# A change to a kernel

A Trainium2 kernel in Tile. Each change is traced through the code before it is run; then its result is given, and at the end why.

## The inputs

From the reference program:

~~~python
kernel_name = 'mk_gnn_preln_d4_gnn_r16_1c521f'
~~~

The reference program's inputs, by name, type and shape:

~~~text
x: float32 [3125, 256]
src: int32 [103125]
dst: int32 [103125]
edge_attr_18: float32 [103125, 18]
edge_attr_64: float32 [103125, 64]
edge_type_8: int32 [103125]
edge_weight: float32 [103125]
L0_gnn_Wqkv: float32 [256, 512]
L0_gnn_bqkv: float32 [512]
L0_gnn_Wk_rpe: float32 [18, 128]
L0_gnn_bk_rpe: float32 [128]
L0_gnn_Wq_rpe: float32 [18, 128]
L0_gnn_bq_rpe: float32 [128]
L1_gnn_Wq: float32 [256, 256]
L1_gnn_bq: float32 [256]
L1_gnn_Wk: float32 [256, 256]
L1_gnn_bk: float32 [256]
L1_gnn_Wv: float32 [256, 256]
L1_gnn_bv: float32 [256]
L1_gnn_We: float32 [64, 32]
L1_gnn_be: float32 [32]
L1_gnn_Wo: float32 [256, 256]
L1_gnn_bo: float32 [256]
L1_gnn_ln1_g: float32 [256]
L1_gnn_ln1_b: float32 [256]
L1_gnn_ln2_g: float32 [256]
L1_gnn_ln2_b: float32 [256]
L1_gnn_W1: float32 [256, 1024]
L1_gnn_b1: float32 [1024]
L1_gnn_W2: float32 [1024, 256]
L1_gnn_b2: float32 [256]
L1_gnn_alpha: float32 [1]
L1_gnn_beta: float32 [1]
L2_gnn_weight: float32 [8, 256, 256]
L2_gnn_gamma: float32 [256]
L2_gnn_beta: float32 [256]
L3_gnn_W: float32 [256, 256]
L3_gnn_attn_l: float32 [4, 64]
L3_gnn_attn_r: float32 [4, 64]
L3_gnn_bias: float32 [256]
~~~

## The kernel

This version passes the check below. Parts that the changes do not touch are left out, as marked.

~~~python
import numpy as np
import concourse.bacc as bacc
import concourse.bass as bass
import concourse.tile as tile
from concourse import mybir
from concourse.bass_utils import run_bass_kernel_spmd
F32 = mybir.dt.float32
F32R = mybir.dt.float32r
BF16 = mybir.dt.bfloat16
I32 = mybir.dt.int32
I16 = mybir.dt.int16
AF = mybir.ActivationFunctionType
OP = mybir.AluOpType
AX = mybir.AxisListType
PSUM = bass.MemoryType.PSUM
# ... lines 16 to 18 left out
CT = 34
CAP = 128 * CT
EP = E + CAP
# ... lines 22 to 24 left out
RW = 400
def run(steps):
    while True:
# ... lines 28 to 34 left out
    def add(self, steps, first=False):
        self.steps.insert(0 if first else len(self.steps), steps)
# ... lines 37 to 40 left out
class Gnn:
    def __init__(self, tc, I, O):
        self.tc, self.nc, self.I, self.O = tc, tc.nc, I, O
        self.behind = []
    def pool(self, name, bufs, space=None):
        return (self.tc.tile_pool(name=name, bufs=bufs, space=space) if space
                else self.tc.tile_pool(name=name, bufs=bufs))
    def rstd(self, pool, mv, P=NB, tag=""):
# ... lines 49 to 54 left out
        yield from self.pause(3)
# ... lines 56 to 58 left out
    def pause(self, n):
        for _ in range(n):
            yield
# ... lines 62 to 72 left out
    def transpose(self, pool, ps, x, name, gb=None, tag="tp"):
# ... lines 74 to 77 left out
        yield from self.pause(2)
        t = pool.tile([128, 2, NB], F32, name=name)
        if gb is None:
            nc.scalar.copy(t, p)
# ... lines 82 to 90 left out
    def split(self, hilo, x):
        nc = self.nc
        nc.scalar.copy(hilo[:, 0], x)
        nc.vector.tensor_sub(hilo[:, 1], x, hilo[:, 0].bitcast(F32))
    def split3(self, pool, parts, x, scale=1.0):
# ... lines 96 to 99 left out
        nc.scalar.copy(parts[:, 1], r)
# ... lines 101 to 111 left out
    def run(self, upto=4):
        tc, nc = self.tc, self.nc
        with self.pool("const", 1) as self.c, self.pool("dram", 1, DRAM) as self.d:
            self.constants()
            self.memory()
            with (self.pool("pa", 1) as a, self.pool("pw", 2) as w, self.pool("tl", 3) as l,
                  self.pool("pps", 1, PSUM) as ps, self.pool("pp", 2, PSUM) as pp):
# ... lines 119 to 193 left out
    def offset(self, row, b, eng=None):
        eng = eng or self.nc.sync
        if len(self.behind) > 1 and eng is self.nc.sync:
            with self.tc.issue_after(self.behind[-2].ins):
                return eng.value_load(row[0:1, b:b + 1], min_val=0, max_val=E)
        return eng.value_load(row[0:1, b:b + 1], min_val=0, max_val=E)
# ... lines 200 to 203 left out
    def prologue(self, a, w, ps):
        tc, nc, I = self.tc, self.nc, self.I
# ... lines 206 to 232 left out
        for b in range(B):
            eng = nc.sync if b % 2 else nc.scalar
            win = bass.ds(self.offset(self.rp_dst, b, eng), CAP)
# ... lines 236 to 248 left out
        G = 31
# ... lines 250 to 291 left out
        for k, rp, bd in ((1, self.rp_dst, self.BD), (2, self.rp_src, self.BS)):
            cn = a.tile([1, B], F32, name="cn%d" % k)
            nc.vector.tensor_sub(cn, rp[:, 1:], rp[:, :B])
            nc.vector.tensor_scalar(cn, cn, CAP + 0.5, 0.0, op0=OP.is_gt, op1=OP.add,
# ... lines 296 to 318 left out
        nc.sync.dma_start(self.SPAN.rearrange("b p k -> p b k"), sp)
        z = a.tile([128, RW], F32, name="z")
        nc.vector.memset(z, 0.0)
        for t in range(CT):
            nc.scalar.dma_start(self.R[E + t * 128:E + (t + 1) * 128], z)
        src, dst, rel = (meta[:, :, :, k] for k in range(3))
        dl = a.tile(sh, F32, name="dl")
        nc.vector.tensor_sub(dl, dst, self.iota_n[:, :B, None].to_broadcast(sh))
        bad = a.tile(sh, F32, name="bad")
        b2 = a.tile(sh, F32, name="b2")
        nc.vector.tensor_scalar(b2, dl, 0.0, None, op0=OP.is_lt)
        nc.vector.scalar_tensor_tensor(bad, dl, NB - 0.5, b2, op0=OP.is_gt, op1=OP.add)
        chi = a.tile(sh, I32, name="chi")
        nc.vector.tensor_scalar(chi, src, -62.0, 1.0 / NB, op0=OP.add, op1=OP.mult)
        chb = a.tile(sh, BF16, name="chb")
        nc.vector.tensor_copy(chb, chi)
        clo = a.tile(sh, F32, name="clo")
        nc.vector.scalar_tensor_tensor(clo, chi, -float(NB), src, op0=OP.mult, op1=OP.add)
        nc.vector.scalar_tensor_tensor(clo, bad, 1000.0, clo, op0=OP.mult, op1=OP.add)
        clb = a.tile(sh, BF16, name="clb")
        nc.vector.tensor_copy(clb, clo)
        nc.vector.tensor_scalar_mul(bad, bad, float(1 << 20))
        si = a.tile(sh, I32, name="si")
        nc.vector.tensor_copy(si, src)
        ix = a.tile(sh, I32, name="ix")
        nc.vector.scalar_tensor_tensor(ix, src, 8.0, rel, op0=OP.mult, op1=OP.add)
        for d, t in ((self.srcD, si), (self.ixD, ix), (self.ewD, ew), (self.dlD, dl), (self.hiD, chb),
                     (self.loD, clb), (self.badD, bad)):
            nc.sync.dma_start(d, t)
        for nm, t, r in (("r0", dl, self.DLR), ("r1", clo, self.LOR)):
            q = a.tile([CT, B, 128], BF16, name=nm)
            for b0 in range(0, B, 4):
                n = min(4, B - b0)
                p = ps.tile([CT, 4, 128], F32, name="pr")
                for i in range(n):
                    nc.tensor.transpose(p[:, i], t[:, b0 + i], self.ident)
                nc.scalar.copy(q[:, b0:b0 + n], p[:, :n])
            nc.sync.dma_start(r.rearrange("b t p -> t b p"), q)
    def l0_tables(self, a, l, pp):
        nc, I = self.nc, self.I
        w0 = a.tile([128, 2, 512], F32, name="w0")
        self.load_w(w0, I["L0_gnn_Wqkv"])
        b0 = a.tile([1, 512], F32, name="b0")
        nc.sync.dma_start(b0, I["L0_gnn_bqkv"].rearrange("(o n) -> o n", o=1))
        for b in range(B):
            sl = slice(b * NB, (b + 1) * NB)
            x = l.tile([NB, D], F32, name="x")
            nc.sync.dma_start(x, I["x"][sl])
            h = l.tile([NB, D], F32, name="h")
            run(self.norm(l, x, h, AF.Relu))
            hT = run(self.transpose(l, pp, h, "hT"))
            p = pp.tile([NB, 512], F32, name="p")
            nc.tensor.matmul(p, lhsT=self.ones[0:1, :NB], rhs=b0, start=True, stop=False)
            for k in range(2):
                nc.tensor.matmul(p, lhsT=hT[:, k], rhs=w0[:, k], start=False, stop=k == 1)
            kv2 = l.tile([NB, 2, 384], F32R, name="kv2")
            self.split(kv2, p[:, 128:])
            q3 = l.tile([NB, 3, 128], BF16, name="q3")
            self.split3(l, q3, p[:, :128], 8.0 ** -0.5)
            nc.sync.dma_start(self.T0kv[sl], kv2.bitcast(F32))
            nc.scalar.dma_start(self.T0q[sl], q3)
    def rows_of(self, pool, rows, b, t0, t1, name):
        r = pool.tile([NB, (t1 - t0) * 128], BF16, name=name)
        self.nc.sync.dma_start(r, bass.AP(tensor=rows.tensor, offset=rows.offset + (b * CT + t0) * 128,
                                          ap=[[0, NB], [1, (t1 - t0) * 128]]))
        return r
    def onehot_edges(self, eng, o, ids, t0, t1):
        n = t1 - t0
        eng.tensor_tensor(
            o, ids[:, t0:t1, None].to_broadcast([128, n, NB]),
            self.iota_f[:, None, :NB].to_broadcast([128, n, NB]), op=OP.is_equal)
        return o
    def onehot_act(self, pool, neg, t0, t1, name):
        nc = self.nc
        o = pool.tile([128, t1 - t0, NB], F32, name=name)
        for t in range(t0, t1):
            nc.scalar.activation(o[:, t - t0], self.iota_f[:, :NB], AF.Abs, bias=neg[:, t:t + 1])
        nc.scalar.activation(o, o, AF.Relu, bias=self.ones[:, 0:1], scale=-1.0)
        return o
    def l0_edges(self):
# ... lines 399 to 405 stand in the diff
            rp2 = c.tile([128, 2, 256], F32R, name="rp2")
            zr = c.tile([128, 512], F32, name="zr")
            nc.vector.memset(zr, 0.0)
            nc.vector.tensor_copy(rp2.rearrange("p k n -> p (k n)"), zr)
            nc.vector.tensor_copy(rp2[0:19, 0], rpe)
            nc.vector.tensor_copy(rp2[32:51, 0], rpe)
            nc.vector.tensor_sub(rp2[0:19, 1], rpe, rp2[0:19, 0].bitcast(F32))
            nc.vector.tensor_sub(rp2[32:51, 1], rpe, rp2[0:19, 0].bitcast(F32))
            eas = [c.tile([128, CAP], F32R, name="eas%d" % i) for i in range(2)]
# ... lines 415 to 426 stand in the diff
            mask = c.tile([128, 128], BF16, name="mask")
            nc.vector.tensor_scalar(mask, self.iota_f, self.iota_p, -2.0, op0=OP.is_le, op1=OP.mult)
            nit = c.tile([128, NB, CT], BF16, name="nit")
            nc.gpsimd.iota(nit, pattern=[[1, NB], [0, CT]], base=0, channel_multiplier=0,
                           allow_small_or_imprecise_dtypes=True)
            lo = self.keep(c, self.loD, BF16, "lo")
            hi = self.keep(c, self.hiD, BF16, "hi")
            bad = self.keep(c, self.badD, F32, "bad")
            kvs, ohls, poss, Xs, hot, ps_, rows, m2s, wins, active = {}, {}, {}, {}, {}, {}, {}, {}, {}, Active()
            def load(b, what):
                if b >= B:
                    return
                if b not in wins:
                    wins[b] = bass.ds(nc.sync.value_load(self.rp_dst[0:1, b:b + 1], min_val=0, max_val=E), CAP)
                if what == "ids":
                    ohls[b] = self.rows_of(c, self.LOR, b, 0, CT, "ohl")
                elif what == "features":
                    for k in range(2):
                        nc.sync.dma_start(eas[b % 2][32 * k:32 * k + 19].bitcast(F32), self.EAS[k][:, wins[b]])
                elif what == "nodes":
# ... lines 447 to 453 stand in the diff
                    h = slice(i * CAP // 2, (i + 1) * CAP // 2)
                    nc.vector.tensor_scalar(ohl[:, h], ohl[:, h], self.iota_p[:NB], None, op0=OP.is_equal)
                    yield
                oh = w.tile([128, B, CT], BF16, name="oh")
                nc.vector.tensor_tensor(oh, hi[:, b, None].to_broadcast([128, B, CT]), nit[:, :B], op=OP.is_equal)
                yield
                m2 = m2s[b] = c.tile([128, 2, CT, B], F32, name="m2")
                active.add(earlier(b, oh))
                ol = c.tile([128, NB, CT], BF16, name="ol")
                for i in range(5):
                    h = slice(i * B, (i + 1) * B)
                    nc.vector.tensor_tensor(ol[:, h], lo[:, b, None].to_broadcast([128, B, CT]), nit[:, h],
                                            op=OP.is_equal)
                    yield
                Xn = c.tile([NB, B, CT + 1], F32, name="Xn")
                for g in range(2):
                    p = ps1.tile([128, 17, B], F32, name="sm", bufs=2)
                    for u in range(17):
                        t = g * 17 + u
                        nc.tensor.matmul(p[:NB, u], lhsT=ol[:, :, t], rhs=oh[:, :, t], start=True, stop=True)
                        if u % 6 == 5:
                            yield
                    yield from self.pause(2)
                    nc.scalar.copy(Xn[:, :, 1 + g * 17:18 + g * 17].rearrange("p h t -> p t h"), p[:NB])
                nc.vector.tensor_copy(Xn[:, :, 0], Xs[b - 1][:, :, CT] if b else self.S0)
                yield
                X = Xs[b] = w.tile([NB, B, CT + 1], F32, name="X")
                f = "p h t -> p (h t)"
                nc.vector.tensor_tensor_scan(X.rearrange(f), keep[:NB].rearrange(f), Xn.rearrange(f), 0.0,
                                             op0=OP.mult, op1=OP.add)
                yield from self.pause(2)
                Xp = w.tile([NB, 2, B, CT + 1], BF16, name="Xs")
                nc.scalar.copy(Xp[:, 0], X)
                yield from self.pause(2)
                nc.vector.tensor_sub(Xp[:, 1], X, Xp[:, 0])
                yield from self.pause(2)
                for g in range(2):
                    p = ps1.tile([128, 17, B], F32, name="sm", bufs=2)
                    for u in range(17):
                        t = g * 17 + u
# ... lines 494 to 500 stand in the diff
                                         oh[:, :, g * 17:(g + 1) * 17].rearrange("p h t -> p t h"))
# ... lines 502 to 507 stand in the diff
                    yield
                nc.vector.tensor_add(rk[:, 0], rk[:, 0], rk[:, 1])
                yield
                poss[b] = w.tile([128, CT], I32, name="pos")
                nc.vector.tensor_add(poss[b], rk[:, 0], bad[:, b])
            def earlier(b, oh):
                ohl, m2 = ohls[b], m2s[b]
                last = None
                for t0 in range(0, CT, 4):
                    n = min(4, CT - t0)
                    p = ps1.tile([128, 4, 128], F32, name="eq")
                    for i in range(n):
                        o = ohl[:, (t0 + i) * 128:(t0 + i + 1) * 128]
                        nc.tensor.matmul(p[:, i], lhsT=o, rhs=o, start=True, stop=False)
                        nc.tensor.matmul(p[:, i], lhsT=self.identb, rhs=mask, start=False, stop=True)
                    if last:
                        nc.vector.tensor_mul(*last)
# ... lines 525 to 531 stand in the diff
                    last = (m2[:, 0, t0:t0 + n], q[:, :n], oh[:, :, t0:t0 + n].rearrange("p h t -> p t h"))
# ... lines 533 to 548 stand in the diff
                if g % 4 == 0:
                    n = min(8, CT - 2 * g) * 128
                    if part == 0:
                        hot[k] = self.rows_of(w3, self.DLR, b, 2 * g, 2 * g + n // 128, "ohr")
                    else:
                        oht = w3.tile([NB, n], F32R, name="oht")
                        nc.vector.tensor_scalar(oht, hot[k], self.iota_p[:NB], None, op0=OP.is_equal)
                        hot[k] = oht
            def project(k, u, part):
                b, g = divmod(k, G)
                if u == 0 and part == 0:
                    ps_[k] = ps.tile([128, 2, 512], F32, name="p")
                p, t = ps_[k], 2 * g + u
                if part == 0:
                    for h in range(2):
                        nc.tensor.matmul(p[:, u, 0:256], lhsT=eas[b % 2][:, t::CT], rhs=rp2[:, h], start=h == 0,
                                         stop=False, skip_group_check=True)
                else:
                    i = t % 8 * 128
                    for h in range(2):
                        nc.tensor.matmul(p[:, u, 128:512], lhsT=hot[k - g % 4][:, i:i + 128], rhs=kvs[b][:, h],
                                         start=False, stop=h == 1, skip_group_check=True)
            def row(k, part):
                if part == 0:
                    rows[k] = [rw.tile([128, 2, RW], F32, name="row")]
                    nc.scalar.copy(rows[k][0][:, :, 0:384], ps_[k][:, :, 128:512])
                elif part == 1:
                    rows[k].append(w.tile([128, 2, 128], F32, name="qk"))
                    nc.vector.tensor_mul(rows[k][1], ps_.pop(k)[:, :, 0:128], rows[k][0][:, :, 0:128])
                else:
                    nc.vector.reduce_sum(rows[k][0][:, :, 384:400],
                                         rows[k][1].rearrange("p t (h d) -> p t h d", h=16), axis=AX.X)
            def scatter(k, u):
                b, g = divmod(k, G)
                t = 2 * g + u
                i = nc.gpsimd.indirect_dma_start(
                    out=self.R, out_offset=bass.IndirectOffsetOnAxis(ap=poss[b][:, t:t + 1], axis=0),
                    in_=rows[k][0][:, u], in_offset=None, bounds_check=E - 1, oob_is_err=False)
                if k or u:
                    tc.declare_no_dep(i.ins, group="scatter", reason="the rows are distinct")
                tc.add_to_no_dep_group("scatter", i.ins)
            for what in ("ids", "more"):
                load(0, what)
            K = B * G
            k = -G
            while k < K:
                if k % G == 0 and k // G + 1 < B:
                    b = k // G + 1
                    load(b, "nodes")
                    load(b, "features")
                    active.add(places(b))
                    active.add(features(b))
                for i in range(3):
                    if i == 0:
                        if 0 <= k + 6 < K:
                            onehot(k + 6, 0)
                    if i == 1 and 0 <= k + 4 < K:
                        onehot(k + 4, 1)
# ... lines 607 to 614 stand in the diff
                k += 1
    def seg_masks(self, w, ps, ids, H):
        nc = self.nc
        d = w.tile([128, CT + 1], F32, name="d")
        nc.vector.memset(d[:, 0:CT + 1:CT], -BIG)
        dt = w.tile([128, CT - 1], F32, name="dt")
        nc.vector.tensor_tensor(dt, ids[:, 1:], ids[:, :-1], op=OP.not_equal)
        yield
        nc.vector.tensor_scalar_mul(d[:, 1:CT], dt, -BIG)
        yield
        nf = w.tile([128, H, CT], F32, name="nf")
        nc.scalar.copy(nf, d[:, None, 0:CT].to_broadcast([128, H, CT]))
        nb = w.tile([128, H, CT], F32, name="nb")
        nc.scalar.copy(nb, d[:, None, 1:CT + 1].to_broadcast([128, H, CT]))
        p = ps.tile([H, 2, 128], F32, name="sp")
        nc.tensor.transpose(p[:, 0], ids[:, 0:1].to_broadcast([128, H]), self.ident)
        nc.tensor.transpose(p[:, 1], ids[:, CT - 1:CT].to_broadcast([128, H]), self.ident)
        yield from self.pause(3)
        si = w.tile([H, 128, 2], F32, name="si")
        nc.scalar.copy(si, p.rearrange("h k p -> h p k"))
        si = si.rearrange("h p k -> h (p k)")
        yield from self.pause(3)
        e = w.tile([H, 257], F32, name="e")
        nc.vector.memset(e[:, 0:257:256], -BIG)
        et = w.tile([H, 255], F32, name="et")
        nc.vector.tensor_tensor(et, si[:, 1:], si[:, :-1], op=OP.not_equal)
        yield
        nc.vector.tensor_scalar_mul(e[:, 1:256], et, -BIG)
        return nf, nb, e
    def seg_shift(self, w, ps, sc, masks, H):
        nc = self.nc
        nf, nb, e = masks
        def scan(name, neg, x, back, shape):
            o = w.tile(shape, F32, name=name)
            f = "p a b -> p (a b)"
            of, nf_, xf = ((t.rearrange(f) if len(t.shape) == 3 else t) for t in (o, neg, x))
            if back:
                of, nf_, xf = of[:, ::-1], nf_[:, ::-1], xf[:, ::-1]
            nc.vector.tensor_tensor_scan(of, nf_, xf, -BIG, op0=OP.add, op1=OP.max)
            return o
        s3 = [128, H, CT]
        F = scan("F", nf, sc, False, s3)
        yield
        G = scan("G", nb, F, True, s3)
        yield
        p = ps.tile([H, 2, 128], F32, name="sp")
        nc.tensor.transpose(p[:, 0], G[:, :, 0], self.ident)
        nc.tensor.transpose(p[:, 1], G[:, :, CT - 1], self.ident)
        yield from self.pause(3)
        q = w.tile([H, 128, 2], F32, name="q2")
        nc.scalar.copy(q, p.rearrange("h k p -> h p k"))
        yield from self.pause(3)
        F2 = scan("F2", e[:, 0:256], q, False, [H, 256])
        yield
        G2 = scan("G2", e[:, 1:257], F2, True, [H, 256])
        yield
        g2 = G2.rearrange("h (p k) -> h k p", k=2)
        r = ps.tile([128, 2, H], F32, name="sp")
        for k in range(2):
            nc.tensor.transpose(r[:, k], g2[:, k], self.ident[:H, :H])
        yield from self.pause(3)
        nc.scalar.copy(G[:, :, 0:CT:CT - 1], r.rearrange("p k h -> p h k"))
        yield
        F = scan("F", nf, G, False, s3)
        yield
        G = scan("G", nb, F, True, s3)
        yield
        nc.vector.tensor_sub(sc, sc, G)
    def l0_attend(self):
        tc, nc, I = self.tc, self.nc, self.I
        GS = [(t, min(t + 4, CT)) for t in range(0, CT, 4)]
        OTHER = (4, 8)
        G, K = len(GS), B * len(GS)
        with (self.pool("a1", 1) as a1, self.pool("aw", 2) as w, self.pool("ao", 4) as ohp,
              self.pool("ak", 5) as kp, self.pool("av", 19) as vp, self.pool("as", 1) as sg, self.pool("af", 1) as f,
              self.pool("aq", 3, PSUM) as pq, self.pool("ap", 1, PSUM) as ps, tc.manual_schedule()):
            ic = a1.tile([NB, CT, 128], F32, name="ic")
            nc.gpsimd.iota(ic, pattern=[[1, CT], [CT, 128]], base=0, channel_multiplier=0,
                           allow_small_or_imprecise_dtypes=True)
            nmid = a1.tile([NB, B], F32, name="nmid")
            nc.vector.tensor_scalar_mul(nmid, self.mid, -1.0)
            blocks, ks, vs, hot, qs, ms, masks, active = {}, {}, {}, {}, {}, {}, {}, Active()
            def load(k):
                b, g = divmod(k, G)
                if g == 0:
                    v = nc.sync.value_load(self.rp_src[0:1, b:b + 1], min_val=0, max_val=E)
                    q = w.tile([NB, 3, 128], BF16, name="q", bufs=3)
                    nc.sync.dma_start(q, self.T0q[b * NB:(b + 1) * NB])
                    blocks[b] = [self.R[bass.ds(v, CAP)].rearrange("(p t) c -> p t c", p=128), q]
                win = blocks[b][0][:, GS[g][0]:GS[g][1]]
                n = GS[g][1] - GS[g][0]
                ks[k] = kp.tile([128, n, 128], F32, name="k")
                nc.sync.dma_start(ks[k], win[:, :, 0:128])
                vs[k] = vp.tile([128, n, 272], F32, name="v")
                nc.sync.dma_start(vs[k], win[:, :, 128:RW])
# ... lines 710 to 785 left out
                def add(g, u):
                    t = GS[g][0] + u
                    if t == 0:
                        agg.append(ps.tile([NB, 272], F32, name="agg"))
                    if t < GS[g][1]:
                        nc.tensor.matmul(agg[0], lhsT=ohs[g][:, u], rhs=vs[b * G + g][:, u], start=t == 0,
                                         stop=t == CT - 1)
# ... lines 793 to 805 left out
            while k < K or active.steps:
                if k == 0:
                    self.l1_weights(a1)
                if 0 <= k + 5 < K:
                    load(k + 5)
                for i in range(5):
                    if i == 0 and 0 <= k + 4 < K:
                        onehot(k + 4, 0)
                    if i == 1 and 0 <= k + 3 < K:
                        onehot(k + 3, 1)
                    if i < 4 and 0 <= k + 2 < K:
                        expand(k + 2, i)
                    if i == 2 and 0 <= k + 1 < K:
                        score(k + 1, 0)
                    if i == 3 and 0 <= k < K:
                        score(k, 1)
                    if i == 4:
                        if (k + 2) % G == G - 1 and 0 <= k + 2 < K:
                            active.add(before((k + 2) // G))
                        if 0 < k <= K:
# ... lines 826 to 833 left out
        nc, I = self.nc, self.I
# ... lines 835 to 840 left out
    def l0_finish(self, w, ps, agg, sl, x=None):
        nc, I = self.nc, self.I
# ... lines 843 to 864 left out
        yield from self.pause(2)
        gT = yield from self.transpose(w, ps, g, "gT", self.ln1)
        yield from self.pause(2)
        p = ps.tile([NB, 512], F32, name="fp")
        yield from self.project(p, gT, self.w1, 256, 768)
        yield from self.pause(3)
# ... lines 871 to 878 left out
        yield from self.pause(2)
# ... lines 880 to 885 left out
        nc.scalar.copy(q2[:, 0], y)
        yield from self.pause(2)
        nc.vector.tensor_sub(q2[:, 1], y, q2[:, 0].bitcast(F32))
        nc.sync.dma_start(self.T1q[sl], q2.bitcast(F32))
    def l1(self):
        tc, nc, I = self.tc, self.nc, self.I
# ... lines 892 to 894 left out
        G = CT // 2
        with (self.pool("b1", 1) as a1, self.pool("bw", 2) as w, self.pool("bo", 5) as ohp,
              self.pool("bf", 1) as f, self.pool("bs", 1) as sg,
              self.pool("bq", 3, PSUM) as pq, self.pool("bp", 1, PSUM) as ps, tc.manual_schedule()):
# ... lines 899 to 904 left out
            def load(b):
                ew = w.tile([128, CT], F32, name="ew", bufs=3)
                nc.sync.dma_start(ew, self.ewD[:, b])
                ids = w.tile([128, CT], F32, name="ids", bufs=3)
                nc.sync.dma_start(ids, self.dlD[:, b])
                q = w.tile([NB, 2, D], F32R, name="q")
                nc.sync.dma_start(q.bitcast(F32), self.T1q[b * NB:(b + 1) * NB])
                ep = w.tile([128, CT, 32], F32, name="ep")
                nc.sync.dma_start(ep, self.EPD[b])
                neg = w.tile([128, CT], F32, name="neg")
                sc = w.tile([128, 8, CT], F32, name="sc")
                blocks[b] = ew, ids, q, ep, neg, sc
# ... lines 917 to 938 left out
            def score(k, part):
                b, g = divmod(k, G)
                t0 = 2 * g
                ep, sc = blocks[b][3], blocks[b][5]
# ... lines 943 to 945 left out
                if part == 0:
                    nc.vector.tensor_add(k4, k4, ep[:, t0:t0 + 2, None].to_broadcast([128, 2, 8, 32]))
# ... lines 948 to 973 left out
                def add(g):
                    v, oh = vs.pop(g), ohs.pop(g)
                    for u in range(2):
                        nc.tensor.matmul(agg, lhsT=oh[:, u], rhs=v[:, u], start=g + u == 0, stop=g == G - 1 and u == 1)
# ... lines 978 to 988 left out
            def finish(agg, b):
                sl = slice(b * NB, (b + 1) * NB)
                yield from self.pause(2)
                x = yield from self.l1_finish(f, ps, agg, sl, min(WAIT, 1 + 8 * (B - 1 - b)))
                active.add(self.l2_table(f, ps, sl, x))
            K = B * G
            masks, active = {}, Active()
            k = -6
            while k < K or active.steps:
                if k == 0:
                    self.l1_finish_weights(a1)
                if k == -6:
                    load(0)
                elif (k + 10) % G == 0 and 0 < (k + 10) // G < B:
                    load((k + 10) // G)
                if 0 <= k + 6 < K and k % 2 == 0:
                    onehot(k + 6)
                for u in range(2):
                    if 0 <= k + 4 < K:
                        gather(k + 4, u)
                    if u == 0 and 0 <= k + 3 < K:
                        expand(k + 3)
                    if 0 <= k + 1 - u < K:
                        score(k + 1 - u, u)
                    active.advance()
                if 0 <= k - 1 < K:
# ... lines 1015 to 1022 left out
        nc, I = self.nc, self.I
# ... lines 1024 to 1042 left out
    def l1_finish(self, w, ps, agg, sl, wait=1):
# ... lines 1044 to 1053 left out
        yield from self.pause(wait)
# ... lines 1055 to 1062 left out
        yield from self.pause(4)
# ... lines 1064 to 1094 left out
        yield from self.pause(3)
# ... lines 1096 to 1103 left out
    def l2_table(self, w, ps, sl, x):
# ... lines 1105 to 1107 left out
        yield from self.pause(2)
# ... lines 1109 to 1111 left out
        for j in range(4):
# ... lines 1113 to 1116 left out
            yield from self.pause(2)
            y = w.tile([NB, 2, D], F32, name="y", bufs=2)
            nc.scalar.copy(y, p)
            nc.sync.dma_start(T2[sl, 2 * j:2 * j + 2], y)
    def l2(self):
        tc, nc, I = self.tc, self.nc, self.I
        with (self.pool("c1", 1) as a1, self.pool("cg", 24) as gp, self.pool("coh", 3) as ohp,
              self.pool("cw", 3) as w, self.pool("cp", 2, PSUM) as ps, self.pool("cq", 1, PSUM) as pq):
            ix = self.keep(a1, self.ixD, I32, "ix")
            dl = self.keep(a1, self.dlD, F32, "dl")
            for b in range(B):
# ... lines 1128 to 1139 left out
                nc.scalar.copy(s, agg)
                nc.sync.dma_start(self.AGG[sl], s)
            self.l2_finish(a1, w, ps, pq)
    def l2_finish(self, a1, w, ps, pq):
        nc, I = self.nc, self.I
# ... lines 1145 to 1168 left out
        for i in range(2):
# ... lines 1170 to 1173 left out
            nc.scalar.copy(sb[:, i], p)
        for b in range(B):
# ... lines 1176 to 1189 left out
            nc.scalar.copy(f[:, 0:D], p)
# ... lines 1191 to 1202 left out
    def l3(self):
        tc, nc, I = self.tc, self.nc, self.I
        with (self.pool("d1", 1) as a1, self.pool("dg", 3) as gp, self.pool("do", 4) as ohp,
              self.pool("dw", 2) as w, self.pool("dp", 2, PSUM) as ps):
# ... lines 1207 to 1256 left out
    def general(self):
        tc, nc, I = self.tc, self.nc, self.I
        with (self.pool("g1", 1) as c, self.pool("gw", 1) as w,
              self.pool("gp", 1, PSUM) as ps):
# ... lines 1261 to 1267 left out
        for H, dv, bounds, tile_, finish, weights in (
# ... lines 1269 to 1272 left out
            with (self.pool("g1", 1) as c, self.pool("gw", 1) as w, self.pool("gf", 1) as f,
                  self.pool("gp", 1, PSUM) as ps):
# ... lines 1275 to 1307 left out
            if not H:
                with self.pool("g1", 1) as c, self.pool("gw", 2) as w, self.pool("gp", 1, PSUM) as ps:
                    self.l2_finish(c, w, ps, ps)
    def g_setup(self, c):
# ... lines 1312 to 1314 left out
        self.We = c.tile([65, 32], F32, name="We")
        nc.sync.dma_start(self.We, self.I["We"])
# ... lines 1317 to 1341 left out
    def g_transpose(self, w, ps, x, K, dt, name):
        p = ps.tile([128, 128], F32, name="t")
        self.nc.tensor.transpose(p[:K], x, self.ident)
        t = w.tile([K, 128], dt, name=name)
        self.nc.scalar.copy(t, p[:K])
# ... lines 1347 to 1361 left out
    def g_l0_edges(self, w, ps, b, j, S):
# ... lines 1363 to 1401 left out
        row = w.tile([128, RW], F32, name="row")
        nc.scalar.copy(row[:, 0:256], a)
# ... lines 1404 to 1406 left out
        nc.vector.tensor_copy(qp, row[:, 0:128])
        nc.vector.tensor_add(row[:, 0:128], row[:, 128:256], kv[:, 0:128])
        nc.vector.tensor_copy(row[:, 128:384], kv[:, 128:384])
        nc.vector.tensor_mul(qp, qp, row[:, 0:128])
        nc.vector.reduce_sum(row[:, 384:400], qp.rearrange("p (h d) -> p h d", h=16), axis=AX.X)
        nc.gpsimd.indirect_dma_start(
            out=self.R, out_offset=bass.IndirectOffsetOnAxis(ap=pos[:, 0:1], axis=0),
            in_=row, in_offset=None, bounds_check=E - 1, oob_is_err=False)
    def g_l0_tile(self, w, ps, b, j):
# ... lines 1416 to 1430 left out
        nc.scalar.copy(oh, p[:, :NB])
# ... lines 1432 to 1443 left out
    def g_l1_tile(self, w, ps, b, j):
# ... lines 1445 to 1448 left out
        nc.sync.dma_start(ea, self.I["ea64"][:, bass.ds(j * 128, 128)])
        ew = w.tile([128, 1], F32, name="ew")
        nc.sync.dma_start(ew, self.I["ew"][bass.ds(j * 128, 128)].rearrange("(p o) -> p o", o=1))
        ep = ps.tile([128, 32], F32, name="a")
        nc.tensor.matmul(ep, lhsT=ea, rhs=self.We, start=True, stop=True)
# ... lines 1454 to 1456 left out
        nc.vector.tensor_add(k3, k3, ep[:, None].to_broadcast([128, 8, 32]))
# ... lines 1458 to 1496 left out
def host(inputs):
    a = {k: np.asarray(v) for k, v in inputs.items()}
    def edges(x, fill):
        return np.concatenate([x, np.full((CAP,) + x.shape[1:], fill, x.dtype)])
# ... lines 1501 to 1503 left out
    r = {"x": a["x"],
# ... lines 1505 to 1507 left out
         "ea18": cols(a["edge_attr_18"]), "ea64": cols(a["edge_attr_64"]),
# ... lines 1509 to 1511 left out
         "We": np.concatenate([a["L1_gnn_We"], a["L1_gnn_be"][None]])}
# ... lines 1513 to 1520 left out
    I = {k: nc.dram_tensor(k, v.shape, mybir.dt.from_np(v.dtype), kind="ExternalInput").ap()
         for k, v in arrays.items()}
# ... lines 1523 to 1526 left out
~~~

## The check

Each version is built for the chip and then run in the instruction-level simulator with its race detector on. The run must end, and the outputs must be finite and agree with the reference within bounds. A version can fail by a data race, a semaphore race, a deadlock, NaN or inf, wrong values, a read of memory that it has not written, or a refusal by the build. The simulator fills memory that was never written with NaN and refuses most reads of bytes that still belong to an earlier tile. Tile gives a tile its slot at its first write; tiles of one tag take their slots in the order in which the code first writes them, while other ready work may be reordered; a deadlock over slots is found when the kernel is built.

## Change 1, to the kernel above

~~~diff
--- before.py
+++ after.py
@@ -399,7 +399,7 @@
         tc, nc, I = self.tc, self.nc, self.I
         G = CT // 2
         with (self.pool("e0", 1) as c, self.pool("ew", 2) as w, self.pool("er", 3) as w3,
-              self.pool("erow", 6) as rw, self.pool("eps", 2, PSUM) as ps, self.pool("eps1", 1, PSUM) as ps1,
+              self.pool("erow", 9) as rw, self.pool("eps", 2, PSUM) as ps, self.pool("eps1", 1, PSUM) as ps1,
               tc.manual_schedule()):
             rpe = c.tile([19, 256], F32, name="rpe")
             nc.sync.dma_start(rpe, I["rpe"])
@@ -415,12 +415,9 @@
             for e in eas:
                 nc.vector.tensor_copy(e.rearrange("p (a n) -> p a n", n=256),
                                       zr[:, None, :256].to_broadcast([128, 17, 256]))
-            e64 = c.tile([128, CAP], F32, name="e64")
-            nc.gpsimd.memset(e64[64:128], 0.0)
-            We = c.tile([128, 4, 32], F32, name="We")
-            nc.vector.memset(We, 0.0)
-            for h in range(4):
-                nc.sync.dma_start(We[0:65, h], I["We"])
+            e64 = [c.tile([65, CAP], F32, name="e64%d" % i) for i in range(2)]
+            We = c.tile([65, 32], F32, name="We")
+            nc.sync.dma_start(We, I["We"])
             keep = c.tile([128, B, CT + 1], F32, name="keep")
             nc.vector.memset(keep, 1.0)
             nc.vector.memset(keep[:, :, 0], 0.0)
@@ -447,7 +444,7 @@
                     kvs[b] = w.tile([NB, 2, 384], F32R, name="kv")
                     nc.sync.dma_start(kvs[b].bitcast(F32), self.T0kv[b * NB:(b + 1) * NB])
                 else:
-                    nc.sync.dma_start(e64[0:65], I["ea64"][:, wins[b]])
+                    nc.sync.dma_start(e64[b % 2], I["ea64"][:, wins[b]])
             def places(b):
                 ohl = ohls[b]
                 for i in range(2):
@@ -494,7 +491,7 @@
                         o = ohl[:, t * 128:(t + 1) * 128]
                         for k in range(2):
                             nc.tensor.matmul(p[:, u], lhsT=o, rhs=Xp[:, k, :, t], start=k == 0, stop=k == 1)
-                        if u % 4 == 3:
+                        if u % 3 == 2:
                             yield
                     yield from self.pause(1)
                     nc.vector.tensor_mul(m2[:, 1, g * 17:(g + 1) * 17], p,
@@ -502,6 +499,7 @@
                     if g:
                         load(b + 1, "ids")
                     yield
+                yield from self.pause(3)
                 rk = w.tile([128, 2, CT], F32, name="rk")
                 for k in range(2):
                     nc.vector.reduce_sum(rk[:, k], m2[:, k], axis=AX.X)
@@ -525,7 +523,7 @@
                     yield
                     m = w3.tile([128, 4, 128], BF16, name="m")
                     nc.scalar.activation(m[:, :n], p[:, :n], AF.Relu)
-                    yield from self.pause(2)
+                    yield from self.pause(3)
                     q = ps1.tile([128, 17, B], F32, name="sm", bufs=2)
                     for i in range(n):
                         nc.tensor.matmul(q[:, i], lhsT=m[:, i], rhs=oh[:, :, t0 + i], start=True, stop=True)
@@ -533,16 +531,16 @@
                 yield
                 nc.vector.tensor_mul(*last)
             def features(b):
+                load(b + 1, "more")
                 ep = w.tile([128, CT, 32], F32, name="ep")
                 for t0 in range(0, CT, 4):
                     n = min(4, CT - t0)
-                    p = ps1.tile([128, 4, 128], F32, name="ep")
+                    p = ps1.tile([128, 4, 32], F32, name="ep")
                     for i in range(n):
-                        nc.tensor.matmul(p[:, i], lhsT=e64[:, t0 + i::CT], rhs=We, start=True, stop=True)
+                        nc.tensor.matmul(p[:, i], lhsT=e64[b % 2][:, t0 + i::CT], rhs=We, start=True, stop=True)
+                    yield from self.pause(3)
+                    nc.scalar.copy(ep[:, t0:t0 + n], p[:, :n])
                     yield from self.pause(2)
-                    nc.scalar.copy(ep[:, t0:t0 + n], p[:, :n, 0:32])
-                    yield from self.pause(2)
-                load(b + 1, "more")
                 nc.sync.dma_start(self.EPD[b], ep)
             def onehot(k, part):
                 b, g = divmod(k, G)
@@ -607,8 +605,8 @@
                     if 0 <= k + 2 < K:
                         for j in range(i * 4 // 3, (i + 1) * 4 // 3):
                             project(k + 2, j // 2, j % 2)
-                    if 0 <= k + 1 < K:
-                        row(k + 1, i)
+                    if 0 <= k + 1 - (i == 0) < K:
+                        row(k + 1 - (i == 0), (i + 2) % 3)
                     if 0 <= k and i < 2:
                         scatter(k, i)
                     active.advance()
~~~

### Trace

1. The hunks, in order.
 - `erow` goes from 6 to 9 buffers of `row` ([128, 2, 400] F32, 3200 B).
 - `e64` becomes two [65, CAP] tiles, and `We` becomes [65, 32]. Two memsets go.
 - `load(.., "more")` writes `e64[b % 2]`.
 - `places` yields at `u % 3 == 2` instead of `u % 4 == 3` in its second PSUM loop, tag `sm`.
 - `places` gains `pause(3)` before `rk`.
 - `earlier` pauses 3 instead of 2 per group, before `q` (tag `sm`).
 - `features` loads block b+1 first, uses `ep` as [128, 4, 32], and pauses 3 then 2.
 - `row` parts shift: at i = 0, 1, 2 the calls are row(k, 2), row(k+1, 0), row(k+1, 1).

2. Space. The code's `-62.0, 1.0 / NB` and the five slices of width B over NB fit NB = 125, B = 25.
 - `e0`: 1024 + 2048 + 2048 + 34816 (`eas`) + 34816 (`e64`) + 128 + 3500 + 256 + 8500 + 1700 + 1700 + 3400 + 8704 + 6800 + 8500 + 3500 = 121440 B.
 - `ew`: 17556 x 2 = 35112. `er`: 7168 x 3 = 21504. `erow`: 28800.
 - Sum 206856 B, about 207232 with 32 B padding, against about 208 KiB usable (the Trainium skill's SBUF page). That leaves about 5,600 B for `const`, whose allocations are left out. The named ones (`ident`, `identb`, `iota_f`, `ones` and small rows) come to about 3 KB, so a fit is likely but not proven.

3. New operands of the `ep` matmul. `e64[b % 2][:, t0 + i::CT]` is 65 x 128 and `We` is 65 x 32, both F32 and both from partition 0. The DMA from `ea64` fills all 65 rows; in `host`, `We` is 64 rows plus the bias. The removed zero rows 65..127 are no longer contracted. The output of 32 columns fits one bank, and the copy reads `p[:, :n]`, all of it written. Legal and fully written.

4. Is `e64[(b+1) % 2]` overwritten before block b-1 has read it? `features` yields 9 x 5 = 45 times, while a block gives 17 x 3 = 51 advances. features(b-1) has emitted its last matmul before features(b) starts. Block 0: load(0, "more") fills slot 0, and features(0) fills slot 1. At b = 24, `if b >= B: return` closes it.

5. Row order. In trip k at i = 0, row(k, 2) is called before scatter(k, 0), so columns 384:400 are traced before the scatter reads them. `ps_[k]` is read by row(k, 0) and row(k, 1) in trip k-1, before project(k+2) claims a `p` slot in trip k. At k = -1, i = 0 asks for row(-1) and is skipped; i = 1, 2 do row(0, 0) and row(0, 1). At k = K-1, row(K-1, 2) still runs. `qk` has two slots and needs two at most. This hunk holds.

6. The generators' relative speed. `m2[:, 0]` is written only by `earlier`, through `nc.vector.tensor_mul(*last)`. It is read in `places` by `nc.vector.reduce_sum(rk[:, k], m2[:, k], axis=AX.X)`. No Python statement makes `places` wait for `earlier`; only the counts of yields do. Question: is the last product still traced before the sum?

7. Yields in `places` up to the first `reduce_sum`.
 - Two for the `ohl` halves and one after `oh`: 3. `active.add(earlier(b, oh))` therefore runs in advance 4 of the block.
 - `ol`: 5, making 8.
 - `Xn`: per g, u = 5 and 11 plus pause 2, so 4; twice is 8, making 16.
 - After `Xn[:, :, 0]`: 1, making 17. Three `pause(2)`: 23.
 - Second loop: u = 2, 5, 8, 11, 14 is 5, pause 1 and a yield: 7 per g, making 37.
 - New `pause(3)`: 40.
 So `reduce_sum` with k = 0 is traced in advance 41. Before the change the loop gave 6 per g and no pause followed: 35 yields, advance 36.

8. Yields in `earlier`. The range gives t0 = 0, 4, ..., 32: 9 groups. Each has one `yield` and now `pause(3)`: 4, so 36. The `yield` after the loop makes 37, and then the final `tensor_mul` writes `m2[:, 0, 32:34]`. Started at advance s, that product is traced at s + 37. Before the change it was 9 x 3 + 1 = 28, so s + 28.

9. What is s? The body of `Active.advance` is left out. `add` appends when `first` is false, so `earlier` stands behind `places`. If the pass sees the appended entry, s = 4; if it walks a copy, s = 5. With s = 4 the product falls in advance 41, behind `places` in the same pass, hence after the sum. With s = 5 it falls in advance 42. Walking the list backwards would also give s = 5. Under each of these the sum comes first. Before the change it was 32 or 33 against 36, correctly ordered.

10. Consequence at b = 0. `rk[:, 0]` sums `m2[:, 0]` over t = 0..33, and columns 32 and 33 (2 x 25 fp32 per partition) have no writer traced before. Dependencies are recorded from traced order, so Tile sees the later product only as a write after the read and orders it behind. Groups up to t = 31 are safe: their last product is at s + 32, 36 or 37. The `m2` slot was taken by earlier writes to the same tile, and nothing fills the tail. Those bytes were never written for this tile, and may belong to tiles of the closed prologue pools.

11. A second margin: `load(b + 1, "ids")` runs after 36 yields, in advance 37. The last `eq` matmuls on the old `ohl` are at s + 32, 36 or 37. With s = 5 the new `ohl` (one slot) is traced before the old one's last reads. The sync DMA would wait for PE work that does not itself need that DMA, so no closed cycle shows in the printed lines. Whether `manual_schedule` objects is not visible here.

12. `sm` slots: `places` holds one and `earlier` holds one, because `last` is consumed before the next `q`. Two buffers suffice, and no slot cycle is added.

13. Weighing. The space sum is close but probably fits, and the `ohl` order is a lesser risk of a build deadlock. The finding that holds for every plausible advance order is step 10: the `earlier` generator gained 9 steps and `places` only 5, so the sum reads `m2[:, 0, 32:34]` before it is written, already at block 0. The forecast is a read of unwritten or stale tile memory.

Verdict before the run: it reads memory that it has not written, or goes out of bounds (chance of passing: 10 in 100).

### Result

The version read memory that it had not written, or went out of bounds.

~~~text
RuntimeError: Attempt to read data for sbuf tensor m2_4978 (id: 1045) accessed memory that's potentially conflicting with
  - j_184 (line 218, 
~~~

## Trying a fix

Step 10 found this fault: the unread tail is `m2[:, 0, 32:34]`, the reader of `m2_4978` is likely `reduce_sum`, and `j_184` (line 218, message cut there) is an earlier tile. Repair must order sum after product; step 11's `ohl` reload shares the slip and moves too.

~~~diff
--- before.py
+++ after.py
@@ -497,8 +497,9 @@
                     nc.vector.tensor_mul(m2[:, 1, g * 17:(g + 1) * 17], p,
                                          oh[:, :, g * 17:(g + 1) * 17].rearrange("p h t -> p t h"))
-                    if g:
-                        load(b + 1, "ids")
                     yield
                 yield from self.pause(3)
+                while b in m2s:
+                    yield
+                load(b + 1, "ids")
                 rk = w.tile([128, 2, CT], F32, name="rk")
                 for k in range(2):
@@ -531,4 +532,5 @@
                 yield
                 nc.vector.tensor_mul(*last)
+                m2s.pop(b)
             def features(b):
                 load(b + 1, "more")
~~~

`places` now yields until `earlier` has traced its last product and popped `m2s[b]`, so the sum and the `ohl` reload follow in every advance order. With s = 4 or 5 they fall in advance 42 or 43 and `pos` in 45 or 46, inside the 51 before `scatter` needs it. No tile is added. The remaining risk is a fault in the other hunks that the first one hid; a pass is likely. Chance of passing: 88 in 100.

The patched version passed the check.

The patched version passed, but was not run on a chip. The handshake through `m2s` cures the fault. The cause's "unread tail" should be unwritten: the sum does read it. "Shares the slip" holds only if s = 5, a guess at the left-out `Active.advance`. No run showed the `ohl` reload at fault; moving it traces it later than needed, since the last reads of the old `ohl` come no later than advance 37.

## Why change 1 failed

The rule comes from the check: most reads of bytes that still belong to an earlier tile are refused, and the message shows that this one was. The message does not name the reading instruction; the two `reduce_sum` calls are the only reads of `m2`, and k = 0 takes the half with the unwritten tail.

What protected these lines before the change was a margin in yields alone: the last product in advance 32 or 33, the sum in 36. Nothing joined the two generators.

A chip would be harmed by the code's own data flow: stale bytes enter `rk`, then `poss`, and so the row addresses of the scatter. Not run.

The trace in hindsight. Steps 6 to 10 decided it, and their counts hold: 40 yields against 37, and 35 against 28 before the change. The message settles step 10's "may belong to tiles of the closed prologue pools" as far as bytes still held by another tile; which pool held it is not printed.

Step 9 rested on the left-out `Active.advance`, and both starts it allowed give the reported order. Step 2's "come to about 3 KB" was a guess. The patched version keeps the same tiles and passed, so space is settled.

Step 11's doubt about the early `load(b + 1, "ids")` is not settled by the patched version, which moves that line behind the wait. The failing version reached the read of `m2`, so its build did not end in a deadlock.

To carry over. When a change adds, removes or moves yields or pauses in generators stepped side by side, recount the steps of each up to every buffer that one writes and the other reads, last partial write included. Where no flag or wait joins them, the yields and the order of stepping alone decide whether the read is traced before the write.
